# Shortening the end of the fused attention and FFN block: the last attention group's drain, its softmax reciprocals and its last probability transpose

A Trainium2 kernel in raw Bass, reviewed for correctness before it was run.

## The reference

~~~python
import numpy as np
import jax
import jax.numpy as jnp
def _softmax(x, axis=-1):
    return jax.nn.softmax(x, axis=axis)
def _gelu(x):
    return jax.nn.gelu(x, approximate=True)
def _silu(x):
    return jax.nn.silu(x)
def _sigmoid(x):
    return jax.nn.sigmoid(x)
def _layernorm(x, axis=-1, eps=1e-05):
    m = jnp.mean(x, axis=axis, keepdims=True)
    v = jnp.var(x, axis=axis, keepdims=True)
    return (x - m) / jnp.sqrt(v + eps)
def _scatter_add(tgt, idx, src, axis=0):
    return tgt.at[idx].add(src)
def _segment_sum(src, seg, n):
    return jax.ops.segment_sum(src, seg, n)
kernel_name = 'mk_prb_d1_jaxref_r4_b26716'
def setup_inputs(seed: int=0):
    np.random.seed(seed)
    _w = jnp.asarray
    def _L0_attn_setup():
        import jax, jax.numpy as jnp
        import numpy as np
        import math
        D_MODEL = 512
        NUM_HEADS = 16
        HEAD_DIM = D_MODEL // NUM_HEADS
        key = jax.random.key(seed)
        k_x, k_wqkv, k_bqkv, k_wo, k_bo = jax.random.split(key, 5)
        B, S = (2, 512)
        scale = 1.0 / math.sqrt(D_MODEL)
        return {'x': jax.random.normal(k_x, (B, S, D_MODEL), dtype=jnp.float32), 'w_qkv': jax.random.normal(k_wqkv, (3 * D_MODEL, D_MODEL), dtype=jnp.float32) * scale, 'b_qkv': jax.random.normal(k_bqkv, (3 * D_MODEL,), dtype=jnp.float32) * 0.01, 'w_out': jax.random.normal(k_wo, (D_MODEL, D_MODEL), dtype=jnp.float32) * scale, 'b_out': jax.random.normal(k_bo, (D_MODEL,), dtype=jnp.float32) * 0.01}
    _L0_attn_in = _L0_attn_setup()
    def _L0_ffn_setup():
        import jax, jax.numpy as jnp
        import numpy as np
        HIDDEN = 512
        INTER = 1408
        B, S = (2, 512)
        def _ternary(key, shape):
            return jax.random.randint(key, shape, -1, 2).astype(jnp.float32)
        key = jax.random.key(seed)
        ks = jax.random.split(key, 7)
        x = jax.random.normal(ks[0], (B, S, HIDDEN), dtype=jnp.float32)
        gate_w = _ternary(ks[1], (INTER, HIDDEN))
        up_w = _ternary(ks[2], (INTER, HIDDEN))
        down_w = _ternary(ks[3], (HIDDEN, INTER))
        gate_s = jax.random.uniform(ks[4], (INTER,), minval=0.01, maxval=0.1, dtype=jnp.float32)
        up_s = jax.random.uniform(ks[5], (INTER,), minval=0.01, maxval=0.1, dtype=jnp.float32)
        down_s = jax.random.uniform(ks[6], (HIDDEN,), minval=0.01, maxval=0.1, dtype=jnp.float32)
        return {'x': x, 'gate_w': gate_w, 'up_w': up_w, 'down_w': down_w, 'gate_s': gate_s, 'up_s': up_s, 'down_s': down_s}
    _L0_ffn_in = _L0_ffn_setup()
    _d = {'L0_attn_x': _L0_attn_in['x'], 'L0_attn_w_qkv': _L0_attn_in['w_qkv'], 'L0_attn_b_qkv': _L0_attn_in['b_qkv'], 'L0_attn_w_out': _L0_attn_in['w_out'], 'L0_attn_b_out': _L0_attn_in['b_out'], 'L0_ffn_gate_w': _L0_ffn_in['gate_w'], 'L0_ffn_up_w': _L0_ffn_in['up_w'], 'L0_ffn_down_w': _L0_ffn_in['down_w'], 'L0_ffn_gate_s': _L0_ffn_in['gate_s'], 'L0_ffn_up_s': _L0_ffn_in['up_s'], 'L0_ffn_down_s': _L0_ffn_in['down_s']}
    _x0 = _d['L0_attn_x']
    _d['L0_attn_x'] = jax.random.normal(jax.random.fold_in(jax.random.key(seed), 1), (16, 512, 512), dtype=_x0.dtype)
    del _x0
    return _d
def reference(L0_attn_x, L0_attn_w_qkv, L0_attn_b_qkv, L0_attn_w_out, L0_attn_b_out, L0_ffn_gate_w, L0_ffn_up_w, L0_ffn_down_w, L0_ffn_gate_s, L0_ffn_up_s, L0_ffn_down_s):
    def _L0_attn_ref(x, w_qkv, b_qkv, w_out, b_out):
        import jax, jax.numpy as jnp
        import numpy as np
        import math
        D_MODEL = 512
        NUM_HEADS = 16
        HEAD_DIM = D_MODEL // NUM_HEADS
        B, S, D = x.shape
        H, Hd = (NUM_HEADS, HEAD_DIM)
        qkv = jnp.einsum('bsd,ed->bse', x, w_qkv) + b_qkv
        qkv = qkv.reshape(B, S, 3, H, Hd)
        q = jnp.transpose(qkv[:, :, 0], (0, 2, 1, 3))
        k = jnp.transpose(qkv[:, :, 1], (0, 2, 1, 3))
        v = jnp.transpose(qkv[:, :, 2], (0, 2, 1, 3))
        scores = jnp.einsum('bhqd,bhkd->bhqk', q, k) / math.sqrt(Hd)
        causal = jnp.triu(jnp.full((S, S), -jnp.inf, dtype=scores.dtype), k=1)
        scores = scores + causal[None, None]
        attn = jax.nn.softmax(scores, axis=-1)
        out = jnp.einsum('bhqk,bhkd->bhqd', attn, v)
        out = jnp.transpose(out, (0, 2, 1, 3)).reshape(B, S, D)
        return jnp.einsum('bsd,ed->bse', out, w_out) + b_out
    def _L0_ffn_ref(x, gate_w, up_w, down_w, gate_s, up_s, down_s):
        import jax, jax.numpy as jnp
        import numpy as np
        HIDDEN = 512
        INTER = 1408
        B, S = (2, 512)
        def _ternary(key, shape):
            return jax.random.randint(key, shape, -1, 2).astype(jnp.float32)
        b, s, h = x.shape
        xf = x.reshape(b * s, h)
        g = jnp.einsum('th,ih->ti', xf, gate_w) * gate_s
        u = jnp.einsum('th,ih->ti', xf, up_w) * up_s
        hdn = jax.nn.silu(g) * u
        out = jnp.einsum('ti,hi->th', hdn, down_w) * down_s
        return out.reshape(b, s, -1)
    x = L0_attn_x
    xn = _layernorm(x, axis=-1)
    x = x + _L0_attn_ref(xn, L0_attn_w_qkv, L0_attn_b_qkv, L0_attn_w_out, L0_attn_b_out) + _L0_ffn_ref(xn, L0_ffn_gate_w, L0_ffn_up_w, L0_ffn_down_w, L0_ffn_gate_s, L0_ffn_up_s, L0_ffn_down_s)
    return x
_drawn_inputs = setup_inputs
def setup_inputs(seed=0):
    import zlib
    import numpy as np
    out = dict(_drawn_inputs(seed))
    spreads = {}
    factors = {'L0_attn_b_qkv': 8.0, 'L0_attn_b_out': 8.0}
    for name, (base, spread) in spreads.items():
        noise = np.random.default_rng([zlib.crc32(name.encode()), seed]).standard_normal(out[name].shape)
        drawn = base * np.exp(spread * noise) if base else spread * noise
        out[name] = jnp.asarray(drawn.astype(out[name].dtype))
    for name, factor in factors.items():
        out[name] = (out[name] * factor).astype(out[name].dtype)
    return out
~~~

## The kernel before

This version passed the check below.

Parts that the change does not touch are left out, as marked.

~~~python
from contextlib import ExitStack
import concourse.bass as bass
from concourse import mybir
ACT = mybir.ActivationFunctionType
ALU = mybir.AluOpType
AX = mybir.AxisListType
F32 = mybir.dt.float32
F16 = mybir.dt.float16
I32 = mybir.dt.int32
D = 512
S = 512
NG = 4
HPG = 4
INTER = 1408
NI = INTER // 128
EPS = 1e-5
XS = 2.0 ** 11
WS = 2.0 ** 13
QS = 2.0 ** 4
PS = 2.0 ** 15
HS = 2.0 ** 4
MASK = -1.0e30
U = 10
NSB = 4
NHT = 14
NSTAT = 8
class Waits:
    def __init__(self, eng):
        self.eng = eng
        self.seen = {}
    def wait_ge(self, sem, value):
        if value > self.seen.get(sem.name, 0):
            self.eng.wait_ge(sem, value)
            self.seen[sem.name] = value
def fused_block(nc, x, w_qkv, b_qkv, w_out, b_out, gate, up, down, gate_s, up_s, down_s, out):
    B = x.shape[0]
# ... lines 37 to 51 left out
def fast_path(nc, ctx, B, x, w_qkv, b_qkv, w_out, b_out, gate, up, down, gate_s, up_s, down_s, out):
    sb = lambda name, shape, dt: ctx.enter_context(nc.sbuf_tensor(name, shape, dt))
    sem = lambda name: ctx.enter_context(nc.semaphore(name))
    NGRP = 4 * B
    NU = U * NGRP
    NF = 2 * NI * B
# ... lines 58 to 67 left out
    def carve(n):
        parts[0] += n
        return small[:, parts[0] - n:parts[0]]
    bq, gsh, cis, half, ones = (carve(n) for n in (12, NI, NI, 1, 1))
    st_m, st_s, st_r, most, fl = (carve(n) for n in (2 * NSTAT, 2 * NSTAT, 2 * NSTAT, 20, 5))
    lst = [carve(9) for _ in range(4)]
    tests = carve(6 * NI)
# ... lines 75 to 78 left out
    vv = sb("vv", [128, 2, 4, 512], F16)
    q32 = [sb(f"q32_{i}", [128, 512], F32) for i in range(2)]
    qkp = [sb(f"qkp{i}", [128, 4, 512], F16) for i in range(2)]
    stk = [sb(f"stk{i}", [96, 4, 2, 512], F16) for i in range(2)]
    phl = [[sb(f"phl{i}", [128, 2, 2, 128 * (i + 1)], F16)] for i in range(3)]
    phl.append([sb(f"phl3_{p}", [128, 2, 2, 512], F16) for p in range(2)])
    pt = [sb(f"pt{i}", [128, 52, 128], F16) for i in range(2)]
    ft = [sb(f"ft{i}", [128, 256], F32) for i in range(3)]
    fh = [sb(f"fh{i}", [128, 256], F32) for i in range(3)]
    ht = sb("ht", [128, NHT, 2, 256], F16)
    x0 = [ht[:, NHT - 8 + 2 * t:NHT - 6 + 2 * t].rearrange("p a b c -> p (a b c)").bitcast(F32) for t in range(4)]
    att = sb("att", [128, 2, 4, 512], F16)
    res = [sb(f"res{i}", [128, 512], F32) for i in range(4)]
    dtmp = q32[0]
    xin = [sb(f"xin{i}", [128, 512], F32) for i in range(2)]
    xhl = [sb(f"xhl{i}", [128, 2, 512], F16) for i in range(2)]
    bank = [ctx.enter_context(nc.psum_tensor(f"bank{i}", [128, 512], F32)) for i in range(8)]
    s_s, s_qk, s_v, s_av, s_o, s_gu, s_dn, s_oe, s_flag = (sem("s_" + n) for n in ("s", "qk", "v", "av", "o", "gu", "dn", "oe", "flag"))
    a_exp, a_rec, a_hi, a_q32, a_vh, a_a32, a_ft, a_up, a_xh, a_w, a_wo, a_ms = (sem("a_" + n) for n in ("exp", "rec", "hi", "q32", "vh", "a32", "ft", "up", "xh", "w", "wo", "ms"))
    v_max, v_rc, v_lo, v_fa, v_fh, v_vl, v_oy, v_dd = (sem("v_" + n) for n in ("max", "rc", "lo", "fa", "fh", "vl", "oy", "dd"))
    v_bn, v_bna, v_var, v_xs, v_xl, v_w, v_wo, v_peak, v_most, v_chk, v_end = (
        sem("v_" + n) for n in ("bn", "bna", "var", "xs", "xl", "w", "wo", "peak", "most", "chk", "end"))
    p_qh, p_ql, p_ah, p_al, p_fm, p_hh, p_fl, p_res, p_dy = (sem("p_" + n) for n in ("qh", "ql", "ah", "al", "fm", "hh", "fl", "res", "dy"))
    p_rs, p_xh, p_w, p_ne, p_set = (sem("p_" + n) for n in ("rs", "xh", "w", "ne", "set"))
    d_small = [sem(f"d_small{i}") for i in range(5)]
    d_w = [sem(f"d_w{i}") for i in range(12)]
    d_ffn = [sem(f"d_ffn{i}") for i in range(15)]
    d_x0 = [sem(f"d_x0{i}") for i in range(4)]
    d_xin = [sem(f"d_xin{i}") for i in range(2)]
    d_xT = [sem(f"d_xT{i}") for i in range(4)]
    d_stk = [sem(f"d_stk{i}") for i in range(4)]
    d_pt = [[sem(f"d_pt{i}")] for i in range(3)] + [[sem(f"d_pt3_{p}") for p in range(2)]]
    d_res = [sem(f"d_res{i}") for i in range(4)]
    d_last = sem("d_last")
    d_y = [sem(f"d_y{i}") for i in range(4)]
    F_WIN = ((2, 2, 4, 5), (0, 2, 4, 5, 8), (0, 2, 4, 5, 7, 8), (0, 0, 2, 3, 4, 5, 8))
    F_FIRST = 1
    f_at = {}
    f = F_FIRST
    for n in range(NU):
        G, k = divmod(n, U)
        for where in (2, 4, 5, 7, 8, 9) if G == 0 else F_WIN[G % 4]:
            if k == where and f < NF:
                f_at[n] = f_at.get(n, ()) + (f,)
                f += 1
    assert f == NF
    AV_K, QK_K = 4, (3, 6)
    v_at, o_at, d_at = {}, {}, {}
    for b in range(B):
        if b == 0:
            v_at[0] = (0, 1, 0)
            v_at[1] = (0, 1, 1)
        else:
            v_at[40 * b] = (b, 0, 0)
            v_at[40 * b + 1] = (b, 0, 1)
            v_at[40 * b + 17] = (b, 1, 0)
            v_at[40 * b + 29] = (b, 1, 1)
        for t, k in enumerate((19, 21, 37, 39) if b < B - 1 else (19, 21, 40, 41)):
            d_at[40 * b + k] = (b, t)
        if b < B - 1:
            for t, k in enumerate((47, 48, 49, 51)):
                o_at[40 * b + k] = (b, t)
    av_at = {U * (G + 1) + AV_K: G for G in range(NGRP)}
    avs_ahead = {bt: sum(n < m for n in av_at) for m, bt in d_at.items()}
    ds_ahead = {G: sum(n < m for n in d_at) for m, G in av_at.items()}
    qk_at = {U * G + (1 if G % 4 == 3 and c == 0 else QK_K[c]): (G + 2, c) for G in range(NGRP - 2) for c in range(2)}
    norm_at = {}
    for b in range(1, B):
        for t in range(4):
            norm_at[40 * b - 40 + 4 * t + (3 if b == 1 else 0)] = (b, t)
    ffn_names = [(name, k) for k in range(NI) for name in ("wg", "wu", "wd")]
    check_at = {40 * (1 + c // 4) + (18, 22, 26, 30)[c % 4]: c for c in range(3 * NI)}
    peak_at = {80 + 12 * c: c for c in range(3 * NI)}
    wout_at = {(20, 24, 28, 32)[k]: k for k in range(4)}
    xin_load_at, xin_turn, xin_free, xin_reader = {}, {}, {}, [None, None]
    later = [(n - (4 if n < 4 else 3), ("norm", *v)) for n, v in norm_at.items()] + [(n - 3, ("check", c)) for n, c in check_at.items()]
    for n, what in sorted(later + [(n - 3, ("wout", k)) for n, k in wout_at.items()]):
        i = what[-1] % 2
# ... lines 157 to 161 left out
    for b in range(B):
        for t in range(4):
            res_at[16 + t if b == 0 else 40 * b + (12, 13, 15, 17)[t]] = (b, t)
    LAST = NU + 6
    early_bank = [bank[i] for i in (4, 5, 0, 1)]
    early_at = {NU - 4: ((0, 0, 6),), NU - 3: ((0, 6, 9), (1, 0, 6)), NU - 2: ((1, 6, 9),), NU + 2: ((2, 0, 9),)}
    early_behind_av = {NU + AV_K: (3,)}
    job_bank, job_free, drained = {}, {}, []
# ... lines 170 to 199 left out
    NCH = len(chunks)
# ... lines 201 to 214 left out
    def tensor_program(eng):
        w = Waits(eng)
        mm = lambda o, lhs, rhs, start, stop, **k: eng.matmul(o, lhs, rhs, start=start, stop=stop, skip_group_check=True, **k)
        def scores(n):
            G, u = divmod(n, U)
            st, bk = stk[G % 2], bank[n % NSB]
            w.wait_ge(d_stk[2 * (G % 2) + u // 5], 96 * (G // 2 + 1))
            w.wait_ge(v_lo, n - NSB + 1)
            for j, qt, off in segs(u):
                W = 128 * (qt + 1)
# ... lines 225 to 240 left out
        def v(b, hf, tp):
# ... lines 242 to 251 left out
            i.then_inc(s_v, 1)
        def av(G):
            b, g = divmod(G, 4)
            for qt in range(3):
                w.wait_ge(d_pt[qt][0], 16 * (2 * G + 2))
            for p in range(2):
                w.wait_ge(d_pt[3][p], 16 * (G + 1))
            w.wait_ge(v_vl, 4 * b + 2 * (g // 2) + 2)
            bk = job_bank_free(("av", G))
            for kt in range(4):
                for k, (vp, pp) in enumerate(((0, 0), (1, 0), (0, 1))):
                    for j in range(4):
                        step = 12 + 2 * (j % 2) + pp
                        a = step * kt + 2 * (j % 2) + pp + kt
                        i = mm(bk[32 * j:32 * j + 32, 128 * kt:512], vv[:, vp, kt, 128 * g + 32 * j:128 * g + 32 * j + 32],
                               pt[j // 2][:, a:a + step * (3 - kt) + 1:step, :], kt == 0 and k == 0, kt == 3 and k == 2,
                               tile_position=(0, 32 * j))
            i.then_inc(s_av, 1)
        def out_products(bk, t, lo, hi):
            prods = [(kt, ap, wp) for kt in range(4) for ap, wp in ((0, 0), (0, 1), (1, 0))]
# ... lines 272 to 274 left out
        def early_products(t, lo, hi):
            w.wait_ge(p_al, 4 * B - 2)
            if hi > 6:
                w.wait_ge(p_al, 4 * B - 1)
            if t < 2:
                w.wait_ge(v_fh, NF // 2)
                w.wait_ge(v_fa, NF)
            else:
                w.wait_ge(v_lo, NU - 5 + t)
            i = out_products(early_bank[t], t, lo, hi)
            if hi == 9:
                i.then_inc(s_oe, 1)
        def o(b, t):
            for k in range(4):
                w.wait_ge(*ready["wout", k])
            w.wait_ge(p_al, 4 * b + 4)
            bk = job_bank_free(("o", b, t))
            out_products(bk, t, 0, 12).then_inc(s_o, 1)
        def gate_up(f):
# ... lines 294 to 298 left out
            xn_waits(w, b)
            if f >= 2 and f % 2 == 0:
                w.wait_ge(v_fh, f // 2)
            if f >= 2 and f % 2:
                w.wait_ge(v_fa, f - 1)
            for z, wt in enumerate((wg, wu)):
                for kt in range(4):
                    for xp in range(2):
                        i = mm(bk[:, 256 * z:256 * z + 256], wt[:, k, kt], xt[:, 4 * xp + kt, 256 * hf:256 * hf + 256],
                               kt == 0 and xp == 0, kt == 3 and xp == 1)
            i.then_inc(s_gu, 1)
        def down_product(b, t):
# ... lines 311 to 315 left out
            for k in range(NI):
                for pp in range(2):
                    i = mm(bk[:, :], ht[:, (f0 + k) % NHT, pp, 128 * (t % 2):128 * (t % 2) + 128], wd[:, k],
                           k == 0 and pp == 0, k == NI - 1 and pp == 1)
            i.then_inc(s_dn, 1)
        v(0, 0, 0)
# ... lines 322 to 328 left out
        for n in range(LAST):
            if n < NU:
                scores(n)
            for t, lo, hi in early_at.get(n, ()):
                early_products(t, lo, hi)
            if n in d_at:
                down_product(*d_at[n])
            if n in av_at:
                av(av_at[n])
            for t in early_behind_av.get(n, ()):
                early_products(t, 0, 9)
            if n in qk_at:
                qk(*qk_at[n])
            if n in v_at:
                v(*v_at[n])
            if n in o_at:
                o(*o_at[n])
            for f in f_at.get(n, ()):
                gate_up(f)
        w.wait_ge(v_chk, 1)
        w.wait_ge(v_lo, NU)
        eng.matmul(bank[3][0:1, 0:3], ones[:, :], flag_p[:, 0:3], start=True, stop=True).then_inc(s_flag, 1)
        w.wait_ge(s_oe, 4)
        w.wait_ge(p_al, 4 * B)
        for t in range(4):
            out_products(early_bank[t], t, 9, 12).then_inc(s_o, 1)
    def scalar_program(eng):
        w = Waits(eng)
        def weight(n):
            w.wait_ge(d_w[n], 16)
            eng.activation(flat(wqkv[:, 0, chunks[n]]), stage[n], ACT.Copy, scale=WS).then_inc(a_w, 1)
        def wout_high(k):
            w.wait_ge(d_xin[k % 2], 16 * xin_turn["wout", k])
            eng.activation(wout[:, 0, k], xin[k % 2][:, :], ACT.Copy, scale=WS).then_inc(a_wo, 1)
        def count_misses(c):
            w.wait_ge(p_ne, c + 1)
            eng.activation(xin[c % 2][:, :], xin[c % 2][:, :], ACT.Abs, accum_out=miss[:, c:c + 1]).then_inc(a_ms, 1)
        def tanh(f):
            k = f % NI
            w.wait_ge(p_set, 7)
            if f >= 3:
                w.wait_ge(*((p_fm, (f - 1) // 2) if f % 2 == 0 else (v_fh, (f - 1) // 2)))
            w.wait_ge(s_gu, f + 1)
            eng.activation(ft[f % 3][:, :], bank[4 + f % 2][:, 0:256], ACT.Tanh, scale=gsh[:, k:k + 1]).then_inc(a_ft, 1)
            if f % 2:
                w.wait_ge(p_set, 8)
                w.wait_ge(p_fl, f - 2)
                eng.activation(fh[f % 3][:, :], bank[4 + f % 2][:, 256:512], ACT.Copy, scale=cis[:, k:k + 1]).then_inc(a_up, 1)
        def drain_qk(G, c):
            m = G % 4 + 4 * c
            w.wait_ge(p_set, 7)
            w.wait_ge(p_ql, 2 * G + c)
            w.wait_ge(s_qk, 2 * G + c + 1)
            eng.activation(q32[1][:, :], job_bank["qk", G, c][:, :], ACT.Identity, bias=bq[:, m:m + 1],
                           scale=QS / (XS * WS)).then_inc(a_q32, 1)
        def drain_av(G):
            g = G % 4
            w.wait_ge(p_al, G)
            w.wait_ge(p_dy, ds_ahead[G])
            w.wait_ge(s_av, G + 1)
            eng.activation(q32[0][:, :], job_bank["av", G][:, :], ACT.Identity, bias=bq[:, 8 + g:9 + g], scale=1.0 / PS).then_inc(a_a32, 1)
        def v_high(b, hf, tp):
            psum = job_bank["v", b, hf, tp][:, :].rearrange("p (a f) -> p a f", a=2)
            if b:
                w.wait_ge(s_av, 4 * (b - 1) + 2 * hf + 2)
            w.wait_ge(s_v, 4 * b + 2 * hf + tp + 1)
            eng.activation(vv[:, 0, 2 * tp:2 * tp + 2, 256 * hf:256 * hf + 256], psum, ACT.Copy, scale=QS / (XS * WS)).then_inc(a_vh, 1)
        def high(n):
            G, u = divmod(n, U)
            pb = bank[n % NSB]
            if n < 2:
                w.wait_ge(d_xT[2], 16)
                w.wait_ge(d_xT[3], 16)
            for j, qt, off in segs(u):
                w.wait_ge(*((d_pt[3][j // 2], 16 * G) if qt == 3 else (d_pt[qt][0], 16 * (2 * G + j // 2))))
            if n % 2 == 0:
                c0 = 2 * (n % NSTAT)
                w.wait_ge(v_rc, n // 2 + 1)
                eng.activation(st_r[:, c0:c0 + 4], st_r[:, c0:c0 + 4], ACT.Copy, scale=PS).then_inc(a_rec, 1)
            w.wait_ge(a_rec, n // 2 + 1)
            for k, (j, qt, off) in enumerate(segs(u)):
                c, W = 2 * (n % NSTAT) + k, 128 * (qt + 1)
                i = eng.activation(part(qt, j)[:, j % 2, 0], pb[:, off:off + W], ACT.Copy, scale=st_r[:, c:c + 1])
            i.then_inc(a_hi, 1)
        def exponent(n):
            pb = bank[n % NSB]
            w.wait_ge(v_max, n + 1)
            for k, (j, qt, off) in enumerate(segs(n % U)):
                c, W = 2 * (n % NSTAT) + k, 128 * (qt + 1)
                i = eng.activation(pb[:, off:off + W], pb[:, off:off + W], ACT.Exp, bias=st_m[:, c:c + 1], scale=-1.0,
                                   accum_out=st_s[:, c:c + 1])
            i.then_inc(a_exp, 1)
        for t in range(4):
            hl = xhl[t][:, 0] if t < 2 else phl[3][0][:, t - 2, 0]
            w.wait_ge(v_xs, t + 1)
            eng.activation(hl, x0[t], ACT.Copy).then_inc(a_xh, 1)
            weight(t)
        for n in range(4, 7):
# ... lines 427 to 440 left out
        for n in range(LAST):
            for f in f_at.get(n - 1, ()):
                tanh(f)
            if n - 1 in qk_at:
                drain_qk(*qk_at[n - 1])
            if n - 1 in v_at:
                v_high(*v_at[n - 1])
            if n - 1 in av_at:
                drain_av(av_at[n - 1])
            if 2 <= n <= NU + 1:
                high(n - 2)
            if n < NU:
                exponent(n)
            if n - 1 in check_at:
                count_misses(check_at[n - 1])
            if n in wout_at:
                wout_high(wout_at[n])
    def vector_program(eng):
        w = Waits(eng)
        def weight_low(n):
            w.wait_ge(a_w, n + 1)
            m = chunks[n]
            eng.scalar_tensor_tensor(flat(wqkv[:, 1, m]), stage[n], WS, flat(wqkv[:, 0, m]), ALU.mult, ALU.subtract).then_inc(v_w, 1)
        def wout_low(k):
            w.wait_ge(a_wo, k + 1)
            eng.scalar_tensor_tensor(wout[:, 1, k], xin[k % 2][:, :], WS, wout[:, 0, k], ALU.mult, ALU.subtract).then_inc(v_wo, 1)
        def statistics(i, t, xi):
            st = lst[t]
            eng.bn_stats(st[:, 0:6], xi).then_inc(v_bn, 1)
            w.wait_ge(v_bn, i + 1)
            eng.bn_aggr(st[:, 6:8], st[:, 0:6]).then_inc(v_bna, 1)
            w.wait_ge(v_bna, i + 1)
            eng.tensor_scalar(st[:, 5:6], st[:, 7:8], EPS, 1.0 / (XS * XS), op0=ALU.add, op1=ALU.mult).then_inc(v_var, 1)
        def scaled(i, t, xi):
            st = lst[t]
            w.wait_ge(p_rs, i + 1)
            eng.tensor_scalar(xi, xi, st[:, 6:7], st[:, 8:9], op0=ALU.subtract, op1=ALU.mult).then_inc(v_xs, 1)
        def reciprocals(n):
            c0 = 2 * (n % NSTAT)
            if n == 0:
                w.wait_ge(p_set, 3)
            w.wait_ge(a_exp, n + 2)
            eng.reciprocal(st_r[:, c0:c0 + 4], st_s[:, c0:c0 + 4]).then_inc(v_rc, 1)
        def maximum(n):
            bk = bank[n % NSB]
            if n == 0:
                w.wait_ge(p_set, 2)
            w.wait_ge(s_s, n + 1)
            for k, (j, qt, off) in enumerate(segs(n % U)):
                c, W = 2 * (n % NSTAT) + k, 128 * (qt + 1)
                i = eng.tensor_tensor_reduce(
                    out=bk[:, off:off + W], in0=bk[:, off:off + W], in1=mask[:, 512 - W:512],
                    scale=-(32.0 ** -0.5) / (QS * QS), scalar=3.0e38, op0=ALU.add, op1=ALU.min, accum_out=st_m[:, c:c + 1])
            i.then_inc(v_max, 1)
        def low(n):
            pb = bank[n % NSB]
            w.wait_ge(a_hi, n + 1)
            for k, (j, qt, off) in enumerate(segs(n % U)):
                c, W = 2 * (n % NSTAT) + k, 128 * (qt + 1)
                i = eng.scalar_tensor_tensor(part(qt, j)[:, j % 2, 1], pb[:, off:off + W], st_r[:, c:c + 1], part(qt, j)[:, j % 2, 0],
                                             ALU.mult, ALU.subtract)
            i.then_inc(v_lo, 1)
        def hidden(f):
            k = f % NI
            tt, hh, bk = ft[f % 3], fh[f % 3], bank[4 + f % 2]
            w.wait_ge(a_ft, f + 1)
            if f % 2:
                w.wait_ge(a_up, f // 2 + 1)
            eng.scalar_tensor_tensor(tt[:, :], tt[:, :], 1.0, bk[:, 0:256], ALU.add, ALU.mult).then_inc(v_fa, 1)
            if f % 2 == 0:
                w.wait_ge(p_set, 8)
                w.wait_ge(p_fl, f - 2)
                w.wait_ge(v_fa, f + 1)
                eng.scalar_tensor_tensor(hh[:, :], bk[:, 256:512], cis[:, k:k + 1], tt[:, :], ALU.mult, ALU.mult).then_inc(v_fh, 1)
        def v_low(b, hf, tp):
            psum = job_bank["v", b, hf, tp][:, :].rearrange("p (a f) -> p a f", a=2)
            half_of = lambda p: vv[:, p, 2 * tp:2 * tp + 2, 256 * hf:256 * hf + 256]
            w.wait_ge(a_vh, 4 * b + 2 * hf + tp + 1)
            eng.scalar_tensor_tensor(half_of(1), psum, QS / (XS * WS), half_of(0), ALU.mult, ALU.subtract).then_inc(v_vl, 1)
        def out_add(b, t):
            bk = job_bank["o", b, t] if b < B - 1 else early_bank[t]
            w.wait_ge(p_dy, 4 * b + t + 1)
            w.wait_ge(s_o, 4 * b + t + 1)
            eng.scalar_tensor_tensor(res[t][:, :], bk[:, :], 1.0 / (QS * WS), res[t][:, :], ALU.mult, ALU.add).then_inc(v_oy, 1)
        def down_scale(b, t):
            w.wait_ge(p_set, 9)
            w.wait_ge(p_dy, 4 * b + t)
            w.wait_ge(p_al, avs_ahead[b, t])
            w.wait_ge(s_dn, 4 * b + t + 1)
            eng.tensor_tensor(dtmp[:, :], job_bank["d", b, t][:, :], dsc[:, :], ALU.mult).then_inc(v_dd, 1)
        def check_most(i):
            if i < 16:
                src = flat(wqkv[:, 0, i]) if i < 12 else wout[:, 0, i - 12]
                w.wait_ge(*ready[("wqkv", i) if i < 12 else ("wout", i - 12)])
            else:
                src = (bq[:, :], cis[:, :], dsc[:, :])[i - 16]
            eng.tensor_reduce(most[:, i:i + 1], src, AX.X, ALU.max, apply_absolute_value=True).then_inc(v_most, 1)
        def check_peak(c):
            name, k = ffn_names[c]
            w.wait_ge(*ready[name, k])
            src = {"wg": flat(wg[:, k]), "wu": flat(wu[:, k]), "wd": wd[:, k]}[name]
            eng.tensor_reduce(peak[:, c:c + 1], src, AX.X, ALU.max, apply_absolute_value=True).then_inc(v_peak, 1)
        def check_end():
# ... lines 544 to 558 left out
            w.wait_ge(v_end, 2)
            eng.tensor_reduce(col(19), col(0, 19), AX.X, ALU.add)
            eng.tensor_reduce(flag_p[:, 0:1], tests[:, :], AX.X, ALU.add).then_inc(v_end, 1)
            w.wait_ge(v_end, 3)
            eng.tensor_tensor(flag_p[:, 0:1], flag_p[:, 0:1], col(19), ALU.add).then_inc(v_chk, 1)
        def check_flag():
            w.wait_ge(s_flag, 1)
            eng.tensor_scalar(flag[:, 0:1], bank[3][0:1, 0:1], 0.5, None, op0=ALU.is_gt)
            eng.tensor_scalar(flag[:, 1:3], bank[3][0:1, 1:3], 0.5, None, op0=ALU.is_lt).then_inc(v_end, 1)
            w.wait_ge(v_end, 4)
            eng.tensor_reduce(flag[:, 3:4], flag[:, 0:3], AX.X, ALU.add).then_inc(v_end, 1)
            w.wait_ge(v_end, 5)
            eng.tensor_copy(flag_i[:, :], flag[:, 3:4]).then_inc(v_end, 1)
# ... lines 572 to 574 left out
        def first_scaled(t):
            w.wait_ge(p_rs, t + 1)
            eng.tensor_scalar(x0[t], x0[t], lst[t][:, 6:7], lst[t][:, 8:9], op0=ALU.subtract, op1=ALU.mult).then_inc(v_xs, 1)
        def first_low(t):
            hl = xhl[t][:, :, :] if t < 2 else phl[3][0][:, t - 2]
            w.wait_ge(a_xh, t + 1)
            eng.tensor_tensor(hl[:, 1], x0[t], hl[:, 0], ALU.subtract).then_inc(v_xl, 1)
        first_statistics(0)
        first_statistics(1)
# ... lines 584 to 591 left out
        weight_low(0)
        first_low(2)
        weight_low(1)
        first_low(3)
        for n in range(2, 7):
            weight_low(n)
        v_low(0, 0, 0)
        for n in range(7, 10):
            weight_low(n)
        v_low(0, 0, 1)
        for n in range(10, 12):
            weight_low(n)
        for f in range(F_FIRST):
            hidden(f)
        for n in range(LAST):
            if n % 2 == 0 and 2 <= n <= NU:
                reciprocals(n - 2)
            if n < NU:
                maximum(n)
            if n <= NU and n - 1 in d_at:
                down_scale(*d_at[n - 1])
            for f in f_at.get(n - 1, ()):
                hidden(f)
            if 2 <= n <= NU + 1:
                low(n - 2)
            if n > NU and n - 1 in d_at:
                down_scale(*d_at[n - 1])
            if n - 1 in v_at:
                v_low(*v_at[n - 1])
            if n - 1 in o_at:
                out_add(*o_at[n - 1])
            if n in norm_at:
                b, t = norm_at[n]
                w.wait_ge(d_xin[t % 2], 16 * xin_turn["norm", b, t])
                statistics(4 * b + t, t, xin[t % 2][:, :])
            if n - 4 in norm_at:
                b, t = norm_at[n - 4]
                hl = xhl[t % 2]
                w.wait_ge(p_xh, 4 * b + t - 3)
                w.wait_ge(v_xs, 4 * b + t + 1)
                eng.tensor_tensor(hl[:, 1], xin[t % 2][:, :], hl[:, 0], ALU.subtract).then_inc(v_xl, 1)
            if n - 2 in norm_at:
                b, t = norm_at[n - 2]
                scaled(4 * b + t, t, xin[t % 2][:, :])
            if n - 1 in wout_at:
                wout_low(wout_at[n - 1])
            if n in peak_at:
                check_peak(peak_at[n])
            if 0 <= n - 40 * (B - 1) < 19:
                check_most(n - 40 * (B - 1))
            if n == NU + 2:
                check_end()
        check_flag()
        for t in range(4):
            out_add(B - 1, t)
    def gpsimd_program(eng):
        w = Waits(eng)
        def load_ffn(i):
            name, lo, hi = ffn_loads[i]
            if name == "wd":
                dst = wd[:, lo:hi]
            else:
                dst = {"wg": wg, "wu": wu}[name][:, lo:hi].rearrange("p k a b -> p k (a b)")
            eng.dma_start(dst, {"wg": gate, "wu": up, "wd": down}[name][lo:hi].rearrange("k p f -> p k f")).then_inc(d_ffn[i], 16)
        def compare(c):
            name, k = ffn_names[c]
            w16 = {"wg": flat(wg[:, k]), "wu": flat(wu[:, k]), "wd": wd[:, k]}[name]
            w.wait_ge(*ready[name, k])
            w.wait_ge(d_xin[c % 2], 16 * xin_turn["check", c])
            eng.tensor_tensor(xin[c % 2][:, :], xin[c % 2][:, :], w16, ALU.subtract).then_inc(p_ne, 1)
        def split_qk(G, c):
            kp, s = qkp[G % 2], q32[1]
            hi, lo = ((1, 0), (2, 3))[c]
            i = 2 * G + c + 1
            for p in range(2):
                w.wait_ge(d_stk[2 * (G % 2) + p], 96 * (G // 2))
            w.wait_ge(a_q32, i)
            eng.tensor_scalar(kp[:, hi], s[:, :], 1.0, 1.0, op0=ALU.mult, op1=ALU.mult).then_inc(p_qh, 1)
            w.wait_ge(p_qh, i)
            eng.tensor_tensor(kp[:, lo], s[:, :], kp[:, hi], ALU.subtract).then_inc(p_ql, 1)
        def split_av(G):
            b, g = divmod(G, 4)
# ... lines 674 to 676 left out
            w.wait_ge(a_a32, G + 1)
            eng.tensor_scalar(att[:, 0, g], q32[0][:, :], 1.0, 1.0, op0=ALU.mult, op1=ALU.mult).then_inc(p_ah, 1)
            w.wait_ge(p_ah, G + 1)
            eng.tensor_tensor(att[:, 1, g], q32[0][:, :], att[:, 0, g], ALU.subtract).then_inc(p_al, 1)
        def split_hidden(f):
            hs, hh = ht[:, f % NHT], fh[f % 3]
# ... lines 683 to 686 left out
            if f % 2:
                w.wait_ge(a_up, f // 2 + 1)
                w.wait_ge(v_fa, f + 1)
                eng.tensor_tensor(hh[:, :], hh[:, :], ft[f % 3][:, :], ALU.mult).then_inc(p_fm, 1)
                w.wait_ge(p_fm, f // 2 + 1)
            else:
                w.wait_ge(v_fh, f // 2 + 1)
            eng.tensor_scalar(hs[:, 0], hh[:, :], 1.0, 1.0, op0=ALU.mult, op1=ALU.mult).then_inc(p_hh, 1)
            w.wait_ge(p_hh, f + 1)
            eng.tensor_tensor(hs[:, 1], hh[:, :], hs[:, 0], ALU.subtract).then_inc(p_fl, 1)
        def residual(b, t):
            w.wait_ge(d_small[4], 16)
            w.wait_ge(d_res[t], 16 * (b + 1))
            eng.tensor_tensor(res[t][:, :], res[t][:, :], bout[:, :], ALU.add).then_inc(p_res, 1)
        def down_add(b, t):
            w.wait_ge(p_res, 4 * b + t + 1)
            w.wait_ge(v_dd, 4 * b + t + 1)
            eng.tensor_tensor(res[t][:, :], res[t][:, :], dtmp[:, :], ALU.add).then_inc(p_dy, 1)
        def root(i, t):
            st = lst[t]
            w.wait_ge(v_var, i + 1)
            eng.tensor_tensor(st[:, 8:9], st[:, 5:6], half[:, :], ALU.pow).then_inc(p_rs, 1)
        def load_xin(what):
# ... lines 710 to 714 left out
            elif what[0] == "wout":
                src = w_out[what[1]]
            else:
                name, k = ffn_names[what[1]]
                src = {"wg": gate, "wu": up, "wd": down}[name][k]
# ... lines 720 to 723 left out
        def load_res(b, t):
            if b:
                w.wait_ge(d_y[t], 16 * b)
            else:
                w.wait_ge(v_w, t + 1)
            eng.dma_start(res[t][:, :], x[b, 128 * t:128 * t + 128, :]).then_inc(d_res[t], 16)
# ... lines 730 to 732 left out
        eng.affine_select(out=mask[:, 384:512], in_=mask[:, 384:512], compare_op=ALU.is_ge, fill=MASK, base=0,
                          pattern=[[-1, 128]], channel_multiplier=1).then_inc(p_set, 1)
        eng.memset(st_s[:, :], 1.0)
        eng.memset(half[:, :], -0.5).then_inc(p_set, 1)
        w.wait_ge(p_set, 3)
        for t in range(4):
            root(t, t)
        w.wait_ge(d_small[0], 16)
        eng.tensor_scalar(bq[:, :], bq[:, :], QS, 1.0, op0=ALU.mult, op1=ALU.mult).then_inc(p_set, 1)
        w.wait_ge(d_small[1], 16)
        w.wait_ge(d_small[2], 16)
        eng.tensor_tensor(cis[:, :], gsh[:, :], cis[:, :], ALU.mult).then_inc(p_set, 1)
        w.wait_ge(p_set, 5)
        eng.tensor_scalar(gsh[:, :], gsh[:, :], 0.5 / XS, 1.0, op0=ALU.mult, op1=ALU.mult).then_inc(p_set, 2)
        eng.tensor_scalar(cis[:, :], cis[:, :], 0.5 * HS / (XS * XS), 1.0, op0=ALU.mult, op1=ALU.mult).then_inc(p_set, 1)
        w.wait_ge(d_xT[3], 16)
        for i in range(6):
# ... lines 750 to 754 left out
        split_qk(1, 0)
        split_qk(1, 1)
        for i in range(8, 12):
            load_ffn(i)
        w.wait_ge(d_small[3], 16)
        eng.tensor_scalar(dsc[:, :], dsc[:, :], 1.0 / HS, 1.0, op0=ALU.mult, op1=ALU.mult).then_inc(p_set, 1)
        load_xin(xin_load_at[-1])
        for f in range(F_FIRST):
            split_hidden(f)
        for n in range(LAST):
            if n - 1 in norm_at:
                b, t = norm_at[n - 1]
                root(4 * b + t, t)
            if n - 1 in qk_at:
                split_qk(*qk_at[n - 1])
            if n - 1 in av_at:
                split_av(av_at[n - 1])
            if n - 4 in res_at:
                residual(*res_at[n - 4])
            if n - 1 in d_at:
                down_add(*d_at[n - 1])
            for f in f_at.get(n - 1, ()):
                split_hidden(f)
            if n in check_at:
                compare(check_at[n])
            if n - 3 in norm_at:
                b, t = norm_at[n - 3]
                i = 4 * b + t
                if t >= 2:
                    w.wait_ge(d_xT[t - 2], 16 * (b + 1))
                elif b >= 2:
                    w.wait_ge(d_xT[t + 2], 16 * b)
                else:
                    w.wait_ge(d_xT[t], 16)
                w.wait_ge(v_xs, i + 1)
                eng.tensor_scalar(xhl[t % 2][:, 0], xin[t % 2][:, :], 1.0, 1.0, op0=ALU.mult, op1=ALU.mult).then_inc(p_xh, 1)
            for i in ffn_load_at.get(n, ()):
                load_ffn(i)
# ... lines 793 to 798 left out
    def sync_program(eng):
# ... lines 800 to 819 left out
        def turn_p(G, p, qt, n):
            nb = 4 * (qt + 1)
            w.wait_ge(s_av, G)
            w.wait_ge(v_lo, n + 1)
            eng.dma_start_transpose(pt[p][:, 12 * qt:12 * qt + nb, :],
                                    part(qt, 2 * p)[:, :, :, :].rearrange("p a b c -> p (a b c)")).then_inc(d_pt[qt][p if qt == 3 else 0], 16)
        for t in range(4):
            eng.dma_start(x0[t], x[0, 128 * t:128 * t + 128, :]).then_inc(d_x0[t], 16)
        for n in range(3):
            load_weight(n)
        for i, (dst, src) in enumerate(((bq[:, :], b_qkv), (gsh, gate_s), (cis, up_s))):
            eng.dma_start(dst, src).then_inc(d_small[i], 16)
        load_weight(3)
        for t in range(4):
            turn_x(0, t, xhl[t] if t < 2 else phl[3][0][:, t - 2])
            load_weight(4 + t)
        for i, (dst, src) in enumerate(((dsc, down_s), (bout, b_out))):
            eng.dma_start(dst[:, :], src.to_broadcast([128, 512])).then_inc(d_small[i + 3], 16)
        for n in range(8, NCH):
            load_weight(n)
        stack(0, 0, (0, 1, 2))
        stack(0, 1, (0, 1, 2))
        for n in range(LAST):
            G, k = divmod(n, U)
            if k == 1 and G:
                turn_p(G - 1, 1, 2, n - 3)
                turn_p(G - 1, 1, 0, n - 3)
            if k == 2 and G:
                turn_p(G - 1, 1, 1, n - 3)
            if n < NU:
                if k in (2, 4) and G + 1 < NGRP:
                    stack(G + 1, k // 4, (0, 1))
                if k in (3, 5) and G + 1 < NGRP:
                    stack(G + 1, k // 5, (2,))
                if k == 5:
                    turn_p(G, 0, 3, n - 4)
                if k == 6:
                    turn_p(G, 0, 2, n - 3)
                    turn_p(G, 0, 0, n - 3)
                if k == 7:
                    turn_p(G, 0, 1, n - 3)
                if k == 9:
                    turn_p(G, 1, 3, n - 3)
# ... lines 863 to 874 left out
    def stored():
        for t in range(4):
            nc.sync.wait_ge(d_y[t], 16 * (B - 1))
        nc.sync.wait_ge(d_last, 64)
    return flag_i, stored
def general_path(nc, ctx, B, x, w_qkv, b_qkv, w_out, b_out, gate, up, down, gate_s, up_s, down_s, out):
    sb = lambda name, shape, dt=F32: ctx.enter_context(nc.sbuf_tensor("g_" + name, shape, dt))
    pe, dve, act, pool, sp = nc.tensor, nc.vector, nc.scalar, nc.gpsimd, nc.sync
    loads = ctx.enter_context(nc.semaphore("g_loads"))
# ... lines 884 to 908 left out
    ps = [ctx.enter_context(nc.psum_tensor(f"g_ps{i}", [128, 512], F32)) for i in range(8)]
# ... lines 910 to 1052 left out
_INS = ["L0_attn_x", "L0_attn_w_qkv", "L0_attn_b_qkv", "L0_attn_w_out", "L0_attn_b_out", "L0_ffn_gate_w",
        "L0_ffn_up_w", "L0_ffn_down_w", "L0_ffn_gate_s", "L0_ffn_up_s", "L0_ffn_down_s"]
def kernel(**inputs):
# ... lines 1056 to 1077 left out
    for name, v in laid.items():
        v = _np.ascontiguousarray(v)
        arrays[f"in_{name}_dram"] = v
        args.append(nc.dram_tensor(f"in_{name}_dram", v.shape, _mybir.dt.from_np(v.dtype), kind="ExternalInput").ap())
    args.append(nc.dram_tensor("out_0_dram", a["L0_attn_x"].shape, _mybir.dt.from_np(_np.dtype("float32")), kind="ExternalOutput").ap())
# ... lines 1083 to 1086 left out
~~~

## The change

The change shortens the serial chain at the end of the kernel, after the last score unit. The last two units get separate reciprocals, so the first of them need not wait for the second. The last probability transpose moves from the sync queue to the scalar queue. The last attention-value product is drained straight from PSUM: the Scalar engine writes the fp16 high half while the Vector engine forms the fp32 value and subtracts to get the low half, which removes the GpSimd split from the tail.

~~~diff
--- before.py
+++ after.py
@@ -109,8 +109,9 @@
     d_stk = [sem(f"d_stk{i}") for i in range(4)]
     d_pt = [[sem(f"d_pt{i}")] for i in range(3)] + [[sem(f"d_pt3_{p}") for p in range(2)]]
     d_res = [sem(f"d_res{i}") for i in range(4)]
     d_last = sem("d_last")
+    a_last, v_last, v_al = (sem(n) for n in ("a_last", "v_last", "v_al"))
     d_y = [sem(f"d_y{i}") for i in range(4)]
     F_WIN = ((2, 2, 4, 5), (0, 2, 4, 5, 8), (0, 2, 4, 5, 7, 8), (0, 0, 2, 3, 4, 5, 8))
     F_FIRST = 1
     f_at = {}
@@ -348,9 +349,10 @@
         w.wait_ge(v_chk, 1)
         w.wait_ge(v_lo, NU)
         eng.matmul(bank[3][0:1, 0:3], ones[:, :], flag_p[:, 0:3], start=True, stop=True).then_inc(s_flag, 1)
         w.wait_ge(s_oe, 4)
-        w.wait_ge(p_al, 4 * B)
+        w.wait_ge(a_last, 1)
+        w.wait_ge(v_al, 1)
         for t in range(4):
             out_products(early_bank[t], t, 9, 12).then_inc(s_o, 1)
     def scalar_program(eng):
         w = Waits(eng)
@@ -382,8 +384,12 @@
             eng.activation(q32[1][:, :], job_bank["qk", G, c][:, :], ACT.Identity, bias=bq[:, m:m + 1],
                            scale=QS / (XS * WS)).then_inc(a_q32, 1)
         def drain_av(G):
             g = G % 4
+            if G == NGRP - 1:
+                w.wait_ge(s_av, G + 1)
+                eng.activation(att[:, 0, g], job_bank["av", G][:, :], ACT.Identity, bias=bq[:, 8 + g:9 + g], scale=1.0 / PS).then_inc(a_last, 1)
+                return
             w.wait_ge(p_al, G)
             w.wait_ge(p_dy, ds_ahead[G])
             w.wait_ge(s_av, G + 1)
             eng.activation(q32[0][:, :], job_bank["av", G][:, :], ACT.Identity, bias=bq[:, 8 + g:9 + g], scale=1.0 / PS).then_inc(a_a32, 1)
@@ -400,13 +406,14 @@
                 w.wait_ge(d_xT[2], 16)
                 w.wait_ge(d_xT[3], 16)
             for j, qt, off in segs(u):
                 w.wait_ge(*((d_pt[3][j // 2], 16 * G) if qt == 3 else (d_pt[qt][0], 16 * (2 * G + j // 2))))
-            if n % 2 == 0:
-                c0 = 2 * (n % NSTAT)
-                w.wait_ge(v_rc, n // 2 + 1)
-                eng.activation(st_r[:, c0:c0 + 4], st_r[:, c0:c0 + 4], ACT.Copy, scale=PS).then_inc(a_rec, 1)
-            w.wait_ge(a_rec, n // 2 + 1)
+            pair, c0 = n // 2 + n // (NU - 1), 2 * (n % NSTAT)
+            if n % 2 == 0 or n == NU - 1:
+                c1 = c0 + (4 if n < NU - 2 else 2)
+                w.wait_ge(v_rc, pair + 1)
+                eng.activation(st_r[:, c0:c1], st_r[:, c0:c1], ACT.Copy, scale=PS).then_inc(a_rec, 1)
+            w.wait_ge(a_rec, pair + 1)
             for k, (j, qt, off) in enumerate(segs(u)):
                 c, W = 2 * (n % NSTAT) + k, 128 * (qt + 1)
                 i = eng.activation(part(qt, j)[:, j % 2, 0], pb[:, off:off + W], ACT.Copy, scale=st_r[:, c:c + 1])
             i.then_inc(a_hi, 1)
@@ -454,8 +461,12 @@
             if n - 1 in check_at:
                 count_misses(check_at[n - 1])
             if n in wout_at:
                 wout_high(wout_at[n])
+            if n == NU + 1:
+                w.wait_ge(s_av, NGRP - 1)
+                w.wait_ge(v_lo, NU)
+                eng.dma_start_transpose(pt[1][:, 12:20, :], phl[1][0][:, :, :, :].rearrange("p a b c -> p (a b c)")).then_inc(d_pt[1][0], 16)
     def vector_program(eng):
         w = Waits(eng)
         def weight_low(n):
             w.wait_ge(a_w, n + 1)
@@ -474,14 +485,14 @@
         def scaled(i, t, xi):
             st = lst[t]
             w.wait_ge(p_rs, i + 1)
             eng.tensor_scalar(xi, xi, st[:, 6:7], st[:, 8:9], op0=ALU.subtract, op1=ALU.mult).then_inc(v_xs, 1)
-        def reciprocals(n):
+        def reciprocals(n, units=2):
             c0 = 2 * (n % NSTAT)
             if n == 0:
                 w.wait_ge(p_set, 3)
-            w.wait_ge(a_exp, n + 2)
-            eng.reciprocal(st_r[:, c0:c0 + 4], st_s[:, c0:c0 + 4]).then_inc(v_rc, 1)
+            w.wait_ge(a_exp, n + units)
+            eng.reciprocal(st_r[:, c0:c0 + 2 * units], st_s[:, c0:c0 + 2 * units]).then_inc(v_rc, 1)
         def maximum(n):
             bk = bank[n % NSB]
             if n == 0:
                 w.wait_ge(p_set, 2)
@@ -521,8 +532,16 @@
             bk = job_bank["o", b, t] if b < B - 1 else early_bank[t]
             w.wait_ge(p_dy, 4 * b + t + 1)
             w.wait_ge(s_o, 4 * b + t + 1)
             eng.scalar_tensor_tensor(res[t][:, :], bk[:, :], 1.0 / (QS * WS), res[t][:, :], ALU.mult, ALU.add).then_inc(v_oy, 1)
+        def last_av():
+            w.wait_ge(p_al, NGRP - 1)
+            w.wait_ge(p_dy, 4 * B)
+            w.wait_ge(s_av, NGRP)
+            eng.tensor_scalar(q32[0][:, :], job_bank["av", NGRP - 1][:, :], 1.0 / PS, bq[:, 11:12], op0=ALU.mult, op1=ALU.add).then_inc(v_last, 1)
+            w.wait_ge(v_last, 1)
+            w.wait_ge(a_last, 1)
+            eng.tensor_tensor(att[:, 1, 3], q32[0][:, :], att[:, 0, 3], ALU.subtract).then_inc(v_al, 1)
         def down_scale(b, t):
             w.wait_ge(p_set, 9)
             w.wait_ge(p_dy, 4 * b + t)
             w.wait_ge(p_al, avs_ahead[b, t])
@@ -603,10 +622,13 @@
             weight_low(n)
         for f in range(F_FIRST):
             hidden(f)
         for n in range(LAST):
-            if n % 2 == 0 and 2 <= n <= NU:
+            if n % 2 == 0 and 2 <= n < NU:
                 reciprocals(n - 2)
+            if n == NU:
+                reciprocals(NU - 2, 1)
+                reciprocals(NU - 1, 1)
             if n < NU:
                 maximum(n)
             if n <= NU and n - 1 in d_at:
                 down_scale(*d_at[n - 1])
@@ -640,8 +662,9 @@
             if 0 <= n - 40 * (B - 1) < 19:
                 check_most(n - 40 * (B - 1))
             if n == NU + 2:
                 check_end()
+        last_av()
         check_flag()
         for t in range(4):
             out_add(B - 1, t)
     def gpsimd_program(eng):
@@ -766,9 +789,9 @@
                 b, t = norm_at[n - 1]
                 root(4 * b + t, t)
             if n - 1 in qk_at:
                 split_qk(*qk_at[n - 1])
-            if n - 1 in av_at:
+            if n - 1 in av_at and av_at[n - 1] < NGRP - 1:
                 split_av(av_at[n - 1])
             if n - 4 in res_at:
                 residual(*res_at[n - 4])
             if n - 1 in d_at:
@@ -843,9 +866,9 @@
             G, k = divmod(n, U)
             if k == 1 and G:
                 turn_p(G - 1, 1, 2, n - 3)
                 turn_p(G - 1, 1, 0, n - 3)
-            if k == 2 and G:
+            if k == 2 and 0 < G < NGRP:
                 turn_p(G - 1, 1, 1, n - 3)
             if n < NU:
                 if k in (2, 4) and G + 1 < NGRP:
                     stack(G + 1, k // 4, (0, 1))
~~~

## The check

The check is the build for the chip, then a run in the instruction-level simulator with its race detector on. The run must end, and the outputs must be finite and agree with the reference within bounds. The ways it can end:

A. it passes
B. a data race: two accesses to the same memory (SBUF, PSUM or DRAM) that nothing orders, a PSUM bank conflict among them
C. a semaphore race: a wait that different increments can meet, or an increment or clear that is not ordered with a wait and can change what the wait sees
D. deadlock or hang: instructions wait on each other for ever, whether the build finds the cycle, the simulator stops, or the run times out
E. NaN or inf turns up in an output or on the way
F. wrong values: finite, but they differ from the reference by more than the check allows
G. a read of memory that was never written or still holds another tile's data, or an access out of bounds
H. the build refuses the kernel: no space, an operand or instruction that the hardware rules do not allow, or a check of the builder such as low-precision accumulation
I. the chip stops the program with an error

## The review, before the run

With B = 16, NGRP = 64, NU = 640 and LAST = 646. `av(63)` sits at n = 644. The scalar engine's `drain_av(63)` runs at n = 645, and the vector engine's `last_av()` runs after its loop.

**Reciprocal counts.** The loop `2 <= n < NU` gives 319 increments of `v_rc`; the two single-unit calls make 320 and 321. In `high`, `pair` is 319 for n = 638 and 320 for n = 639, so the waits are 320 and 321. `a_rec` reaches 320 at n = 638 and 321 at n = 639. The columns are 12:14 and 14:16 of 16, matching `c1 = c0 + 2`. The `a_exp` waits of 639 and 640 are met by scalar iterations 638 and 639. Safe.

**The moved transpose.** `turn_p(63, 1, 1, 639)` waited for `s_av >= 63` and `v_lo >= 640`, and the scalar copy waits for the same. The destination `pt[1][:, 12:20]`, the source `phl[1][0]` and the semaphore `d_pt[1][0]` also agree. Sync skips its copy through `0 < G < NGRP`.

The total on `d_pt[1][0]` stays 128 × 16 = 2048, as `av(63)` asks. `high(639)` has already waited for 2032 on the scalar engine, so the previous increment is complete before the new DMA is issued. No semaphore race.

A weaker point is that sync's `turn_p(63, 1, 2, ...)` and `turn_p(63, 1, 0, ...)` need only `v_lo >= 639`. Nothing orders them with the scalar queue's transpose. The Trainium skill, "DMA: Bandwidth & Descriptors", says transposes in flight from SP and ACT together can silently corrupt both destinations. Their byte ranges in `pt` are disjoint, so a byte-level race check would not object.

**`att[:, 0, 3]` and `att[:, 1, 3]`.** The old readers are the batch-14 output products, which precede `av(63)` on the tensor engine; both writers wait for `s_av >= 64`. The old GpSimd writer `split_av(59)` is covered by `p_al >= 62`, which the scalar engine saw in `drain_av(62)`, and by 63 on the vector engine. Early products stop at index 9, so they read only kt 0 to 2. The final products wait for `a_last` and `v_al`. Safe.

**`q32[0]`, also `dtmp`.** `p_al >= NGRP - 1` covers `split_av(62)`, and `p_dy >= 4 * B` covers the last `down_add`. The vector engine's own write and read are separated by `v_last`. Safe.

**Remaining waits on `p_al`.** It now stops at 63. `avs_ahead` is at most 63, `o` asks for at most 60 and early products for 63. No visible wait asks for 64.

**Deadlock.** `last_av` needs `s_av = 64`, `p_dy = 64` and `a_last`. None of these depends on `check_flag` or on a later vector instruction. The tensor engine's flag product needs `v_chk`, issued before `last_av`. No cycle.

**Numerics.** Bias column 11 is 8 + g for g = 3, and the scale is still 1/PS. A one-step rounding difference between the two fp32 computations goes into the low half. Three extra semaphores fit.

**The PSUM bank of `("av", 63)` deserves the least trust.** The scalar engine waits for `s_av` and runs `eng.activation(att[:, 0, g], job_bank["av", G][:, :], ...)`. The vector engine waits for `p_al`, `p_dy` and the same `s_av`, then runs `eng.tensor_scalar(q32[0][:, :], job_bank["av", NGRP - 1][:, :], ...)`. Its `w.wait_ge(a_last, 1)` comes only after that read.

Both engines therefore read the same 128 × 512 bank with nothing between them. The vector engine's last other work is at n = 642, so both are likely to be parked on `s_av` and start together. The Trainium skill, "PSUM — Partial Sum Buffer", counts ScalarE-read against VectorE-read on one bank and quadrant as a collision that returns wrong data.

The older code avoids this overlap everywhere it is shown. Odd `hidden(f)` waits for `a_up` before it reads `bk[:, 0:256]`, although its operands do not need that copy. `v_low` follows `a_vh`, and `low` follows `a_hi`. Moving the `a_last` wait above the `tensor_scalar` would close the gap. The doubt is whether the detector counts two reads as a bank conflict; if it does not, the rest holds.

Chances: A 0.40, B 0.50, C 0.02, D 0.02, E 0.01, F 0.01, G 0.01, H 0.02, I 0.01.

Forecast: B

## The result

The version failed with a data race.

~~~text
RaceCondition: Serialization hazard (transpose DMA then transpose DMA): the earlier instruction completes at semaphore $202 >= 2048 and engine Activation has only waited for $202 >= 2032 when the current instruction issues; two descriptor streams (different issuing engines or SWDGE queues) may have crossbar transposes in flight at the same time. On trn2 both complete with status ok while whole source rows can land in the wrong columns of both destinations. Make that engine wait for the value the earlier instruction completes at, its full completion count: a smaller count, or waiting only until the earlier instruction has issued, is not enough.
Earlier instruction:
I-36259 :  SP DmaTransposeAnt wait:S[v_lo]>=639 out=[dt.float16@pt1_set+3072:[[6656, 128], [128, 12], [1, 128]]] in=[dt.float16@phl2_set:[[1536, 128], [1, 1536]]] tile_src_rows=16 tile_src_cols=128  update:S[d_pt2]+=16
Current instruction:
I-30097 : ACT DmaTransposeAnt wait:S[v_lo]>=640 out=[dt.float16@pt1_set+1536:[[6656, 128], [128, 8], [1, 128]]] in=[dt.float16@phl1_set:[[1024, 128], [1, 1024]]] tile_src_rows=16 tile_src_cols=128  update:S[d_pt1]+=16
~~~

## The repair

A later version passed the same check. Against the failing version:

~~~diff
--- before.py
+++ after.py
@@ -104,19 +104,19 @@
     d_w = [sem(f"d_w{i}") for i in range(12)]
     d_ffn = [sem(f"d_ffn{i}") for i in range(15)]
     d_x0 = [sem(f"d_x0{i}") for i in range(4)]
     d_xin = [sem(f"d_xin{i}") for i in range(2)]
     d_xT = [sem(f"d_xT{i}") for i in range(4)]
     d_stk = [sem(f"d_stk{i}") for i in range(4)]
     d_pt = [[sem(f"d_pt{i}")] for i in range(3)] + [[sem(f"d_pt3_{p}") for p in range(2)]]
     d_res = [sem(f"d_res{i}") for i in range(4)]
     d_last = sem("d_last")
-    a_last, v_last, v_al = (sem(n) for n in ("a_last", "v_last", "v_al"))
+    v_ah, v_al = (sem("v_" + n) for n in ("ah", "al"))
     d_y = [sem(f"d_y{i}") for i in range(4)]
     F_WIN = ((2, 2, 4, 5), (0, 2, 4, 5, 8), (0, 2, 4, 5, 7, 8), (0, 0, 2, 3, 4, 5, 8))
     F_FIRST = 1
     f_at = {}
     f = F_FIRST
     for n in range(NU):
         G, k = divmod(n, U)
         for where in (2, 4, 5, 7, 8, 9) if G == 0 else F_WIN[G % 4]:
             if k == where and f < NF:
@@ -344,19 +344,18 @@
                 v(*v_at[n])
             if n in o_at:
                 o(*o_at[n])
             for f in f_at.get(n, ()):
                 gate_up(f)
         w.wait_ge(v_chk, 1)
         w.wait_ge(v_lo, NU)
         eng.matmul(bank[3][0:1, 0:3], ones[:, :], flag_p[:, 0:3], start=True, stop=True).then_inc(s_flag, 1)
         w.wait_ge(s_oe, 4)
-        w.wait_ge(a_last, 1)
         w.wait_ge(v_al, 1)
         for t in range(4):
             out_products(early_bank[t], t, 9, 12).then_inc(s_o, 1)
     def scalar_program(eng):
         w = Waits(eng)
         def weight(n):
             w.wait_ge(d_w[n], 16)
             eng.activation(flat(wqkv[:, 0, chunks[n]]), stage[n], ACT.Copy, scale=WS).then_inc(a_w, 1)
         def wout_high(k):
@@ -379,22 +378,18 @@
         def drain_qk(G, c):
             m = G % 4 + 4 * c
             w.wait_ge(p_set, 7)
             w.wait_ge(p_ql, 2 * G + c)
             w.wait_ge(s_qk, 2 * G + c + 1)
             eng.activation(q32[1][:, :], job_bank["qk", G, c][:, :], ACT.Identity, bias=bq[:, m:m + 1],
                            scale=QS / (XS * WS)).then_inc(a_q32, 1)
         def drain_av(G):
             g = G % 4
-            if G == NGRP - 1:
-                w.wait_ge(s_av, G + 1)
-                eng.activation(att[:, 0, g], job_bank["av", G][:, :], ACT.Identity, bias=bq[:, 8 + g:9 + g], scale=1.0 / PS).then_inc(a_last, 1)
-                return
             w.wait_ge(p_al, G)
             w.wait_ge(p_dy, ds_ahead[G])
             w.wait_ge(s_av, G + 1)
             eng.activation(q32[0][:, :], job_bank["av", G][:, :], ACT.Identity, bias=bq[:, 8 + g:9 + g], scale=1.0 / PS).then_inc(a_a32, 1)
         def v_high(b, hf, tp):
             psum = job_bank["v", b, hf, tp][:, :].rearrange("p (a f) -> p a f", a=2)
             if b:
                 w.wait_ge(s_av, 4 * (b - 1) + 2 * hf + 2)
             w.wait_ge(s_v, 4 * b + 2 * hf + tp + 1)
@@ -456,22 +451,18 @@
                 drain_av(av_at[n - 1])
             if 2 <= n <= NU + 1:
                 high(n - 2)
             if n < NU:
                 exponent(n)
             if n - 1 in check_at:
                 count_misses(check_at[n - 1])
             if n in wout_at:
                 wout_high(wout_at[n])
-            if n == NU + 1:
-                w.wait_ge(s_av, NGRP - 1)
-                w.wait_ge(v_lo, NU)
-                eng.dma_start_transpose(pt[1][:, 12:20, :], phl[1][0][:, :, :, :].rearrange("p a b c -> p (a b c)")).then_inc(d_pt[1][0], 16)
     def vector_program(eng):
         w = Waits(eng)
         def weight_low(n):
             w.wait_ge(a_w, n + 1)
             m = chunks[n]
             eng.scalar_tensor_tensor(flat(wqkv[:, 1, m]), stage[n], WS, flat(wqkv[:, 0, m]), ALU.mult, ALU.subtract).then_inc(v_w, 1)
         def wout_low(k):
             w.wait_ge(a_wo, k + 1)
             eng.scalar_tensor_tensor(wout[:, 1, k], xin[k % 2][:, :], WS, wout[:, 0, k], ALU.mult, ALU.subtract).then_inc(v_wo, 1)
@@ -527,25 +518,22 @@
             psum = job_bank["v", b, hf, tp][:, :].rearrange("p (a f) -> p a f", a=2)
             half_of = lambda p: vv[:, p, 2 * tp:2 * tp + 2, 256 * hf:256 * hf + 256]
             w.wait_ge(a_vh, 4 * b + 2 * hf + tp + 1)
             eng.scalar_tensor_tensor(half_of(1), psum, QS / (XS * WS), half_of(0), ALU.mult, ALU.subtract).then_inc(v_vl, 1)
         def out_add(b, t):
             bk = job_bank["o", b, t] if b < B - 1 else early_bank[t]
             w.wait_ge(p_dy, 4 * b + t + 1)
             w.wait_ge(s_o, 4 * b + t + 1)
             eng.scalar_tensor_tensor(res[t][:, :], bk[:, :], 1.0 / (QS * WS), res[t][:, :], ALU.mult, ALU.add).then_inc(v_oy, 1)
-        def last_av():
-            w.wait_ge(p_al, NGRP - 1)
-            w.wait_ge(p_dy, 4 * B)
-            w.wait_ge(s_av, NGRP)
-            eng.tensor_scalar(q32[0][:, :], job_bank["av", NGRP - 1][:, :], 1.0 / PS, bq[:, 11:12], op0=ALU.mult, op1=ALU.add).then_inc(v_last, 1)
-            w.wait_ge(v_last, 1)
-            w.wait_ge(a_last, 1)
+        def split_last_av():
+            w.wait_ge(a_a32, NGRP)
+            eng.tensor_scalar(att[:, 0, 3], q32[0][:, :], 1.0, 1.0, op0=ALU.mult, op1=ALU.mult).then_inc(v_ah, 1)
+            w.wait_ge(v_ah, 1)
             eng.tensor_tensor(att[:, 1, 3], q32[0][:, :], att[:, 0, 3], ALU.subtract).then_inc(v_al, 1)
         def down_scale(b, t):
             w.wait_ge(p_set, 9)
             w.wait_ge(p_dy, 4 * b + t)
             w.wait_ge(p_al, avs_ahead[b, t])
             w.wait_ge(s_dn, 4 * b + t + 1)
             eng.tensor_tensor(dtmp[:, :], job_bank["d", b, t][:, :], dsc[:, :], ALU.mult).then_inc(v_dd, 1)
         def check_most(i):
             if i < 16:
@@ -657,19 +645,19 @@
                 scaled(4 * b + t, t, xin[t % 2][:, :])
             if n - 1 in wout_at:
                 wout_low(wout_at[n - 1])
             if n in peak_at:
                 check_peak(peak_at[n])
             if 0 <= n - 40 * (B - 1) < 19:
                 check_most(n - 40 * (B - 1))
             if n == NU + 2:
                 check_end()
-        last_av()
+        split_last_av()
         check_flag()
         for t in range(4):
             out_add(B - 1, t)
     def gpsimd_program(eng):
         w = Waits(eng)
         def load_ffn(i):
             name, lo, hi = ffn_loads[i]
             if name == "wd":
                 dst = wd[:, lo:hi]
@@ -861,19 +849,19 @@
         for n in range(8, NCH):
             load_weight(n)
         stack(0, 0, (0, 1, 2))
         stack(0, 1, (0, 1, 2))
         for n in range(LAST):
             G, k = divmod(n, U)
             if k == 1 and G:
                 turn_p(G - 1, 1, 2, n - 3)
                 turn_p(G - 1, 1, 0, n - 3)
-            if k == 2 and 0 < G < NGRP:
+            if k == 2 and G:
                 turn_p(G - 1, 1, 1, n - 3)
             if n < NU:
                 if k in (2, 4) and G + 1 < NGRP:
                     stack(G + 1, k // 4, (0, 1))
                 if k in (3, 5) and G + 1 < NGRP:
                     stack(G + 1, k // 5, (2,))
                 if k == 5:
                     turn_p(G, 0, 3, n - 4)
                 if k == 6:
~~~

## Which parts matter

Each of these was run through the same check:

- only the part of the repair at lines 353 to 353 (from `w.wait_ge(a_last, 1)`) of the failing version: failed with a data race, as before
- only the part of the repair at lines 388 to 391 (from `if G == NGRP - 1:`) of the failing version: failed with a data race, as before
- only the part of the repair at lines 465 to 468 (from `if n == NU + 1:`) of the failing version: deadlocked ("DeadlockException: Deadlock detected! / simulate(): machine quiescent with 7 timeline(s) still parked — deadlock: /   core 0 I-16916: parked on SemWait { wait: SyncWait { sync_type: semaphore, id: 201, ant_name: Some("d_pt1"), wait_mode: sem_ge_imm, wait_value: Some(2048), wait_reg: None }, receive_overhead_ns: 12 }")
- the repair without its part at lines 465 to 468 (from `if n == NU + 1:`) of the failing version: failed with a data race, as before

## Why

**The fault.** The change moves one crossbar transpose from the sync queue (SP) to the scalar queue (ACT). Other transposes of the same group stay on SP, and ACT does not wait for all of them to complete.

**The two instructions.** With B = 16, NGRP = 64 and NU = 640. On SP at n = 641, `divmod(n, U)` gives G = 64 and k = 1, so SP issues `turn_p(G - 1, 1, 2, n - 3)`, which is `turn_p(63, 1, 2, 638)`. It waits for `s_av` 63 and `v_lo` 639. Its destination starts at column 12·2 = 24 of `pt[1]`, which is element 24·128 = 3072, and spans 12 columns. That is the tool's earlier instruction, `pt1_set+3072`.

The ACT instruction is the added block under `if n == NU + 1:`. It writes `pt[1][:, 12:20, :]`, element 12·128 = 1536, eight columns. It waits for `s_av` 63 and `v_lo` 640.

**The arithmetic.** `d_pt[2][0]` gets 16 from each of two transposes per group. The SP transpose is the 128th, so it completes at 16·128 = 2048. In the code shown, ACT waits on this semaphore only in `high`, through `(d_pt[qt][0], 16 * (2 * G + j // 2))`. The largest value, with G = 63 and j // 2 = 1, is 16·127 = 2032. That wait guards the reuse of the `phl` buffer and, on this semaphore, covers only the transposes before this one. `v_lo` 640 shows that the Vector engine finished its last low halves and says nothing about the SP transfer. So ACT may issue while the SP transpose is in flight, which is the tool's "2048" against "2032". The byte ranges are disjoint; the hazard is two transposing streams at once.

The tool names one pair. By the same reading, `turn_p(63, 1, 0, 638)` and the group's second `qt == 3` transpose, `turn_p(63, 1, 3, 636)`, have no completing ACT wait in the code shown either.

**The repair.** Two edits act on this fault. One deletes the four ACT lines, 465 to 468. The other restores `if k == 2 and G:`, so that SP issues `turn_p(63, 1, 1, 639)` at n = 642. The last group's probability transposes are then all on one issuing engine again. This cures the hazard rather than hiding it.

The runs agree. The whole repair without the deletion again fails with a data race, so the rest of it does not suffice; that version issues the moved transpose on both engines. The deletion alone deadlocks. In `av(63)` the tensor engine waits for `d_pt[1][0]` at 16·(2·63 + 2) = 2048, and the sync loop, with `0 < G < NGRP`, never issues the transpose that would raise it there. The two edits without the rest were not run.

**Unrelated lines.** The edits at line 353 and at lines 388 to 391, each alone, fail as before. The change from `last_av` to `split_last_av` and the semaphore renames belong to the separate `att` drain. The split reciprocals stay in the passing version.

**Not settled.** In the failing version ACT and the Vector engine both read the bank of `("av", 63)` after the same `s_av` wait. The message compares ACT's waits when the transpose issues, before `drain_av(63)` in ACT's program order. No run reached that pair of reads with the transpose hazard removed: the deletion alone kept them in the code but deadlocked on `d_pt1`, which `av(63)` waits for before them. The repair removes both, so the evidence does not say whether the checker would reject the reads.

## On a chip

Yes: the Trainium skill, "DMA: Bandwidth & Descriptors", says transposes in flight together from SP and ACT can put whole source rows in the wrong columns of both destinations, with status ok. Here the destinations are parts of `pt[1]` that `av(63)` reads, so the last group's attention output could be wrong. This rests on that page and the tool message; no chip run is shown.

## The review in hindsight

The letter was right, but the place it trusted least was not where the check stopped. The review did describe the true fault: it named `turn_p(63, 1, 2, ...)`, said that "Nothing orders them with the scalar queue's transpose", and cited the rule on silent corruption. It then set this aside with "Their byte ranges in `pt` are disjoint, so a byte-level race check would not object." That assumed the race detector compares bytes only, which nothing shown established.

The count was also within reach. The same section worked out 2032 for `d_pt[1][0]` from `high(639)`. The same formula for `d_pt[2][0]` gives 2032 against the 2048 at which the SP transpose completes.

Order in the program mattered too. `av(63)` waits for all of that group's transposes, so the transpose hazard comes before any read of the `("av", 63)` bank and was the likelier first failure.

The double PSUM read is a real concern by the page it cited, but no run shown confirms or refutes it as a fault of this check.

## What to carry to other kernels

When a DMA transpose moves to another issuing engine, list every transpose issued from any other engine that may be in flight with it. For each issued earlier, find a wait that puts the new engine behind its full completion, for instance that engine's own wait for the full count; for each issued later, find a wait that puts its own engine behind the moved one's full completion. Disjoint destinations do not help, because the rule is about streams, not bytes. A wait that guards buffer reuse may cover only the previous transpose, so compare its value with the count at which the current one completes. When such an instruction is taken out of one program, check that another still supplies its semaphore increment: deleting it from one side alone deadlocked here.
